# Q/K/V projection moved to split float32r operands (rounded part plus remainder), with reordered ScalarE and VectorE prologue work and an earlier GpSimd split of step 1's row maxima

A Trainium2 kernel in raw Bass, reviewed for correctness before it was run.

## The reference

~~~python
import numpy as np
import jax
import jax.numpy as jnp
def _softmax(x, axis=-1):
    return jax.nn.softmax(x, axis=axis)
def _gelu(x):
    return jax.nn.gelu(x, approximate=True)
def _silu(x):
    return jax.nn.silu(x)
def _sigmoid(x):
    return jax.nn.sigmoid(x)
def _layernorm(x, axis=-1, eps=1e-05):
    m = jnp.mean(x, axis=axis, keepdims=True)
    v = jnp.var(x, axis=axis, keepdims=True)
    return (x - m) / jnp.sqrt(v + eps)
def _scatter_add(tgt, idx, src, axis=0):
    return tgt.at[idx].add(src)
def _segment_sum(src, seg, n):
    return jax.ops.segment_sum(src, seg, n)
kernel_name = 'mk_prb_d1_jaxref_r8_bd78e9'
def setup_inputs(seed: int=0):
    np.random.seed(seed)
    _w = jnp.asarray
    def _L0_attn_setup():
        import jax, jax.numpy as jnp
        import numpy as np
        D_MODEL = 256
        N_QUERY = 4
        N_HEAD = 8
        D_HEAD = D_MODEL // (N_QUERY * N_HEAD)
        D_KV = D_HEAD * N_HEAD
        BATCH, SEQ = (2, 256)
        key = jax.random.key(seed)
        ks = jax.random.split(key, 5)
        w_scale = 1.0 / np.sqrt(D_MODEL).astype(np.float32)
        x = jax.random.normal(ks[0], (BATCH, SEQ, D_MODEL), jnp.float32)
        Wq = jax.random.normal(ks[1], (D_MODEL, D_MODEL), jnp.float32) * w_scale
        Wk = jax.random.normal(ks[2], (D_KV, D_MODEL), jnp.float32) * w_scale
        Wv = jax.random.normal(ks[3], (D_KV, D_MODEL), jnp.float32) * w_scale
        memory = jax.random.normal(ks[4], (D_KV, D_KV), jnp.float32) * 0.02
        memory_norm = jnp.ones((D_KV, 1), jnp.float32)
        memory_weight = jnp.ones((1,), jnp.float32)
        return dict(x=x, Wq=Wq, Wk=Wk, Wv=Wv, memory=memory, memory_norm=memory_norm, memory_weight=memory_weight)
    _L0_attn_in = _L0_attn_setup()
    def _L0_ffn_setup():
        import jax, jax.numpy as jnp
        import numpy as np
        B, S, H = (4, 256, 256)
        INTER = 512
        E = 8
        TOPK = 2
        SHARED_I = INTER * 2
        def moe_forward(hidden_states, router_w, w1, w2, w_gate, w_up, w_down):
            b, s, h = hidden_states.shape
            x = hidden_states.reshape(-1, h)
            T = x.shape[0]
            logits = x @ router_w
            top_logits, top_indices = jax.lax.top_k(logits, TOPK)
            scores = jax.nn.softmax(top_logits, axis=-1)
            flat_idx = top_indices.reshape(-1)
            sorted_pos = jnp.argsort(flat_idx, stable=True)
            permuted = x[sorted_pos // TOPK]
            expert_ids = flat_idx[sorted_pos]
            out = jnp.zeros((T * TOPK, h), x.dtype)
            for e in range(E):
                mask = (expert_ids == e)[:, None]
                f1 = permuted * mask @ w1[e]
                g, u = jnp.split(f1, 2, axis=-1)
                act = jax.nn.silu(g) * u
                out = out + jnp.where(mask, act @ w2[e], 0.0)
            unperm = jnp.zeros_like(out).at[sorted_pos].set(out)
            combined = (unperm.reshape(T, TOPK, h) * scores[..., None]).sum(axis=1)
            shared = jax.nn.silu(x @ w_gate) * (x @ w_up) @ w_down
            return (combined + shared).reshape(b, s, h)
        key = jax.random.key(seed)
        ks = jax.random.split(key, 7)
        s = 0.02
        return {'hidden_states': jax.random.normal(ks[0], (B, S, H), jnp.float32), 'router_w': jax.random.normal(ks[1], (H, E), jnp.float32) * s, 'w1': jax.random.normal(ks[2], (E, H, 2 * INTER), jnp.float32) * s, 'w2': jax.random.normal(ks[3], (E, INTER, H), jnp.float32) * s, 'w_gate': jax.random.normal(ks[4], (H, SHARED_I), jnp.float32) * s, 'w_up': jax.random.normal(ks[5], (H, SHARED_I), jnp.float32) * s, 'w_down': jax.random.normal(ks[6], (SHARED_I, H), jnp.float32) * s}
    _L0_ffn_in = _L0_ffn_setup()
    _d = {'L0_attn_x': _L0_attn_in['x'], 'L0_attn_Wq': _L0_attn_in['Wq'], 'L0_attn_Wk': _L0_attn_in['Wk'], 'L0_attn_Wv': _L0_attn_in['Wv'], 'L0_attn_memory': _L0_attn_in['memory'], 'L0_attn_memory_norm': _L0_attn_in['memory_norm'], 'L0_attn_memory_weight': _L0_attn_in['memory_weight'], 'L0_ffn_router_w': _L0_ffn_in['router_w'], 'L0_ffn_w1': _L0_ffn_in['w1'], 'L0_ffn_w2': _L0_ffn_in['w2'], 'L0_ffn_w_gate': _L0_ffn_in['w_gate'], 'L0_ffn_w_up': _L0_ffn_in['w_up'], 'L0_ffn_w_down': _L0_ffn_in['w_down']}
    _x0 = _d['L0_attn_x']
    _d['L0_attn_x'] = jax.random.normal(jax.random.fold_in(jax.random.key(seed), 1), (4, 512, 256), dtype=_x0.dtype)
    del _x0
    return _d
def reference(L0_attn_x, L0_attn_Wq, L0_attn_Wk, L0_attn_Wv, L0_attn_memory, L0_attn_memory_norm, L0_attn_memory_weight, L0_ffn_router_w, L0_ffn_w1, L0_ffn_w2, L0_ffn_w_gate, L0_ffn_w_up, L0_ffn_w_down):
    def _L0_attn_ref(x, Wq, Wk, Wv, memory, memory_norm, memory_weight):
        import jax, jax.numpy as jnp
        import numpy as np
        D_MODEL = 256
        N_QUERY = 4
        N_HEAD = 8
        D_HEAD = D_MODEL // (N_QUERY * N_HEAD)
        D_KV = D_HEAD * N_HEAD
        BATCH, SEQ = (2, 256)
        b, s, d = x.shape
        q = x @ Wq.T
        k = x @ Wk.T
        v = x @ Wv.T
        qh = q.reshape(b, s, N_QUERY, N_HEAD, D_HEAD)
        kh = k.reshape(b, s, N_HEAD, D_HEAD)
        vh = v.reshape(b, s, N_HEAD, D_HEAD)
        scale = np.float32(1.0 / np.sqrt(np.float32(D_HEAD)))
        scores = jnp.einsum('bsqhd,bthd->bqhst', qh, kh) * scale
        probs = jax.nn.softmax(scores, axis=-1)
        a_dot = jnp.einsum('bqhst,bthd->bsqhd', probs, vh)
        a_dot = a_dot.reshape(b, s, N_QUERY * N_HEAD, D_HEAD)
        sigma_q = jax.nn.elu(q.reshape(b, s, N_QUERY, D_KV))
        a_mem = sigma_q @ memory / (sigma_q @ memory_norm)
        a_mem = a_mem.reshape(b, s, N_QUERY * N_HEAD, D_HEAD)
        w = jax.nn.sigmoid(memory_weight)
        out = a_dot * (1.0 - w) + a_mem * w
        return out.reshape(b, s, D_MODEL)
    def _L0_ffn_ref(hidden_states, router_w, w1, w2, w_gate, w_up, w_down):
        import jax, jax.numpy as jnp
        import numpy as np
        B, S, H = (4, 256, 256)
        INTER = 512
        E = 8
        TOPK = 2
        SHARED_I = INTER * 2
        def moe_forward(hidden_states, router_w, w1, w2, w_gate, w_up, w_down):
            b, s, h = hidden_states.shape
            x = hidden_states.reshape(-1, h)
            T = x.shape[0]
            logits = x @ router_w
            top_logits, top_indices = jax.lax.top_k(logits, TOPK)
            scores = jax.nn.softmax(top_logits, axis=-1)
            flat_idx = top_indices.reshape(-1)
            sorted_pos = jnp.argsort(flat_idx, stable=True)
            permuted = x[sorted_pos // TOPK]
            expert_ids = flat_idx[sorted_pos]
            out = jnp.zeros((T * TOPK, h), x.dtype)
            for e in range(E):
                mask = (expert_ids == e)[:, None]
                f1 = permuted * mask @ w1[e]
                g, u = jnp.split(f1, 2, axis=-1)
                act = jax.nn.silu(g) * u
                out = out + jnp.where(mask, act @ w2[e], 0.0)
            unperm = jnp.zeros_like(out).at[sorted_pos].set(out)
            combined = (unperm.reshape(T, TOPK, h) * scores[..., None]).sum(axis=1)
            shared = jax.nn.silu(x @ w_gate) * (x @ w_up) @ w_down
            return (combined + shared).reshape(b, s, h)
        return moe_forward(hidden_states, router_w, w1, w2, w_gate, w_up, w_down)
    x = L0_attn_x
    xn = _layernorm(x, axis=-1)
    x = x + _L0_attn_ref(xn, L0_attn_Wq, L0_attn_Wk, L0_attn_Wv, L0_attn_memory, L0_attn_memory_norm, L0_attn_memory_weight) + _L0_ffn_ref(xn, L0_ffn_router_w, L0_ffn_w1, L0_ffn_w2, L0_ffn_w_gate, L0_ffn_w_up, L0_ffn_w_down)
    return x
_drawn_inputs = setup_inputs
def setup_inputs(seed=0):
    import zlib
    import numpy as np
    out = dict(_drawn_inputs(seed))
    spreads = {'L0_attn_memory_norm': (1.0, 0.2)}
    factors = {'L0_ffn_router_w': 4.749,
     'L0_ffn_w1': 4.095,
     'L0_ffn_w2': 4.101,
     'L0_attn_Wk': 4.227,
     'L0_attn_Wv': 3.893,
     'L0_ffn_w_gate': 3.361,
     'L0_ffn_w_up': 3.315,
     'L0_ffn_w_down': 3.316}
    for name, (base, spread) in spreads.items():
        noise = np.random.default_rng([zlib.crc32(name.encode()), seed]).standard_normal(out[name].shape)
        drawn = base * np.exp(spread * noise) if base else spread * noise
        out[name] = jnp.asarray(drawn.astype(out[name].dtype))
    for name, factor in factors.items():
        out[name] = (out[name] * factor).astype(out[name].dtype)
    return out
~~~

## The kernel before

This version passed the check below.

Parts that the change does not touch are left out, as marked.

~~~python
from contextlib import ExitStack
import numpy as np
import concourse.bass as bass
from concourse import mybir
F32 = mybir.dt.float32
BF16 = mybir.dt.bfloat16
F32R = mybir.dt.float32r
I32 = mybir.dt.int32
U32 = mybir.dt.uint32
ALU = mybir.AluOpType
ACT = mybir.ActivationFunctionType
X_AXIS = mybir.AxisListType.X
P = 128
def wait(eng, sem, value):
    if isinstance(value, int) and value <= 0:
        return
    eng.wait_ge(sem, value)
def build(nc, x, wqT, wkT, wvT, memory, memory_norm, memory_weight, router_w, w1, w2, w_gate, w_up, w_down, out):
    BATCH, SEQ, D = x.shape
    T = BATCH * SEQ
    NT = T // P
    KD = D // P
    DKV = wkT.shape[1]
    DH = 8
    H = DKV // DH
    G = D // DKV
    ST = SEQ // P
    STEPS = BATCH * H
    E, _, F2 = w1.shape
    F = F2 // 2
    FS = w_gate.shape[1]
    TOPK = 2
    TILES = (T * TOPK + E * (P - 1)) // P
    SLOTS = TILES * P
    SCALE = float(np.float32(1.0 / np.sqrt(np.float32(DH))))
    EPS = 1e-5
    Q_PART = (0, 0, 1, 1, 0, 2)
    K_PART = (0, 1, 0, 1, 2, 0)
    NC = len(Q_PART)
    R = NC * DH
    RM = R + 3
    HALF = 64
    PAIR = G // 2
    MEMW = DKV + 1
    assert (D, DKV, H, G, ST, E, F, FS, TILES) == (256, 64, 8, 4, 4, 8, 512, 1024, 39)
    q_stacks = nc.dram_tensor("q_stacks", [G, H, R, T], BF16, kind="Internal").ap()
    k_stacks = nc.dram_tensor("k_stacks", [H, R, T], BF16, kind="Internal").ap()
    slot_x = nc.dram_tensor("slot_x", [SLOTS, D], F32, kind="Internal").ap()
    slot_y = nc.dram_tensor("slot_y", [SLOTS, D], F32, kind="Internal").ap()
    x_rows = x.rearrange("b s d -> (b s) d")
    out_rows = out.rearrange("b s d -> (b s) d")
    with ExitStack() as ctx:
        def sb(name, shape, dt=F32):
            return ctx.enter_context(nc.sbuf_tensor(name, shape, dt))
        def sem(name):
            return ctx.enter_context(nc.semaphore(name))
        ps = ctx.enter_context(nc.psum_tensor("ps", [P, 8, 512], F32))
        acc = sb("acc", [P, NT, D])
        xn = sb("xn", [P, NT, D])
        xnT = sb("xnT", [P, KD, T])
        with nc.sbuf_tensor("split", [P, 24576], F32R) as split:
            pass
        big = sb("big", [P, 24576])
        with nc.sbuf_tensor("att_r", [P, 9216], F32R) as att_r:
# ... lines 65 to 103 left out
        oT_sb = sb("oT_sb", [P, 2, 32, DH + 1])
        otmp = sb("otmp", [P, 2, 32, DH])
        e_x = sb("e_x", [P, 2, D])
        rank, total, run_a, run_b = [big[:, 22288 + 256 * n:22544 + 256 * n].rearrange("p (w e) -> p w e", e=E)
                                     for n in range(4)]
        gt = big[:, 23312:23440].rearrange("p (e c) -> p e c", e=E)
        le = big[:, 23440:23440 + TILES * E].rearrange("p (j e) -> p j e", e=E)
        qf = big[:, 0:4096].rearrange("p (m t) -> p m t", m=KD)
        qr = big[:, 4096:8192].rearrange("p (m t) -> p m t", m=KD)
        qc = [big[:, 8192 + 2048 * n:8192 + 2048 * (n + 1)].bitcast(BF16).rearrange("p (m t) -> p m t", m=KD)
              for n in range(3)]
        kv = big[:, 14336:16384]
        kf = kv[0:DKV, :]
        kr = big[0:DKV, 16384:18432]
        qe = big[:, 14336:18432].rearrange("p (m t) -> p m t", m=KD)
        kc = [big[0:DKV, 18432 + 1024 * n:18432 + 1024 * (n + 1)].bitcast(BF16) for n in range(3)]
        wq_sb = big[:, 21504:22016].rearrange("p (k n) -> p k n", k=KD)
        wkv_sb = big[:, 22016:22272].rearrange("p (k n) -> p k n", k=KD)
        mtmp = big[:, 4096:6144].rearrange("p (a d) -> p a d", a=8)
        w1_sb = big[:, 0:16384].rearrange("p (e k n) -> p e k n", e=E, k=KD)
        w2_sb = big[:, 16384:24576].rearrange("p (e k n) -> p e k n", e=E, k=F // P)
        probs = att[:, 0:4096].rearrange("p (a g s) -> p a g s", a=2, g=G)
        q_st = [att[:, c:c + 512].bitcast(BF16).rearrange("p (g s) -> p g s", g=PAIR)
                for c in (6144, 6656, 7168, 4096)]
        k_st = [att[:, c:c + 256].bitcast(BF16) for c in (8192, 8448, 8704, 4608)]
        wg_sb = att[:, 0:2048].rearrange("p (k n) -> p k n", k=KD)
        wu_sb = att[:, 2048:4096].rearrange("p (k n) -> p k n", k=KD)
        wd_sb = att[:, 4096:6144].rearrange("p (k n) -> p k n", k=FS // P)
        sh_silu = att[:, 6144:7168].rearrange("p (a n) -> p a n", a=2)
        late_silu = att[:, 0:1024].rearrange("p (a n) -> p a n", a=2)
        sh_h = att[:, 7168:8192].rearrange("p (a n) -> p a n", a=2)
        silu_buf = [sh_silu, xnT[:, :, 0:512]]
        h_buf = [sh_h, o_sb]
        wg_late = att[:, 6912:8960].rearrange("p (k n) -> p k n", k=KD)
        wu_late = xnT[:, :, 0:FS]
        wd_late = [v_all[:, 4 * f:4 * f + 4, :].rearrange("p c n -> p (c n)") for f in range(4)] + \
                  [o_sb[:, f // 2, D * (f % 2):D * (f % 2 + 1)] for f in range(4)]
        w_hi, w_lo = [[split[:, 1536 * f + 768 * n:1536 * f + 768 * (n + 1)] for f in range(FS // P)] for n in range(2)]
        x_hi, x_lo = [split[:, 12288 + 2048 * n:14336 + 2048 * n].rearrange("p (k n) -> p k n", k=KD) for n in range(2)]
        h_hi, h_lo = [[split[:, 16384 + 1536 * a + 512 * n:16896 + 1536 * a + 512 * n] for n in range(3)]
                      for a in range(2)]
        h_full = [att[:, 1024 + 512 * n:1536 + 512 * n] for n in range(3)]
# ... lines 146 to 156 left out
        x_loaded = [sem(f"x_loaded{n}") for n in range(4)]
        proj_loaded = sem("proj_loaded")
        small_loaded = sem("small_loaded")
        mem_loaded = sem("mem_loaded")
        mem_zero = sem("mem_zero")
        router_zero = sem("router_zero")
        ident_zero = sem("ident_zero")
        ident_ready = sem("ident_ready")
        eye_ready = sem("eye_ready")
        consts_ready = sem("consts_ready")
        slots_cleared = sem("slots_cleared")
        dve_step = sem("dve_step")
        act_step = sem("act_step")
        pool_step = sem("pool_step")
        var_ready = sem("var_ready")
        sd_ready = sem("sd_ready")
        xn_ready = sem("xn_ready")
        xT_in_psum = sem("xT_in_psum")
        xT_copied = sem("xT_copied")
        lT_in_psum = sem("lT_in_psum")
        lT_copied = sem("lT_copied")
        logits_in_psum = sem("logits_in_psum")
        logits_copied = sem("logits_copied")
        v_in_psum = sem("v_in_psum")
        v_copied = sem("v_copied")
        qk_in_psum = sem("qk_in_psum")
        qk_copied = sem("qk_copied")
        part_hi = sem("part_hi")
        residual = sem("residual")
        part_mid = sem("part_mid")
        part_lo = sem("part_lo")
        stacks_written = sem("stacks_written")
        q_min = sem("q_min")
        q_elu_parts = sem("q_elu_parts")
        sigma_ready = sem("sigma_ready")
        mem_in_psum = sem("mem_in_psum")
        mem_used = sem("mem_used")
        mem_added = sem("mem_added")
# ... lines 195 to 258 left out
        NF = FS // P
        RING = (4, 5, 7)
        TURNS, MAX_AT, OUT_AT = 18, 4, 13
        def turn_of(u):
            return u + (u >= MAX_AT) + (u >= OUT_AT - 1)
        UNITS = ((0, 2), (2, 5), (5, 8), (8, 12))
# ... lines 265 to 274 left out
        FIRST = 2 * NF
        LAST = 2 * NF
        HIDDEN = {2: range(0, 2), 3: range(2, 4), 4: range(4, 7), 5: range(7, 10), 6: range(10, 13), 7: range(13, 16)}
        NLOOP = STEPS // 4
        PAIRS = STEPS // 2
        @block.sync
        def _(sp):
            for n in range(4):
                sp.dma_start(acc[:, 4 * n:4 * n + 4, :],
                             x_rows[512 * n:512 * (n + 1), :].rearrange("(c p) d -> p c d", p=P))\
                  .then_inc(x_loaded[n], 16)
            sp.dma_start(wkv_sb[:, :, 0:DKV], wkT.rearrange("(k p) n -> p k n", p=P)).then_inc(proj_loaded, 16)
            sp.dma_start(wq_sb, wqT.rearrange("(k p) n -> p k n", p=P)).then_inc(proj_loaded, 16)
            sp.dma_start(wkv_sb[:, :, DKV:2 * DKV], wvT.rearrange("(k p) n -> p k n", p=P)).then_inc(proj_loaded, 16)
            sp.wait_ge(router_zero, 1)
            sp.dma_start(router[:, :, 0:E], router_w.rearrange("(k p) n -> p k n", p=P)).then_inc(proj_loaded, 16)
            sp.dma_start(wg_sb, w_gate.rearrange("(k p) n -> p k n", p=P)).then_inc(shw_loaded, 16)
            sp.dma_start(wu_sb, w_up.rearrange("(k p) n -> p k n", p=P)).then_inc(shw_loaded, 16)
# ... lines 293 to 307 left out
            for part, done in ((0, part_hi), (1, part_mid), (2, part_lo)):
                sp.wait_ge(done, 1)
                for c in range(NC):
                    if K_PART[c] == part:
                        sp.dma_start(k_stacks[:, DH * c:DH * (c + 1), :], kc[part][:, :]).then_inc(stacks_written, 16)
            for part, done in ((0, part_hi), (1, part_mid), (2, part_lo)):
                for m in range(KD):
# ... lines 315 to 386 left out
        def _(pool):
            count = [0]
            def link(ins):
                count[0] += 1
                ins.then_inc(pool_step, 1)
                pool.wait_ge(pool_step, count[0])
            pool.memset(ident[:, :], 0.0).then_inc(ident_zero, 1)
            pool.wait_ge(ident_zero, 1)
# ... lines 395 to 411 left out
            pool.affine_select(out=before[:, :], in_=ones[:, 0:P], compare_op=ALU.is_gt, fill=0.0,
                               base=0, pattern=[[1, P]], channel_multiplier=-1).then_inc(consts_ready, 1)
            def scatter(first, count):
                for n in range(first, first + count):
                    pool.indirect_dma_start(
                        out=slot_x, out_offset=bass.IndirectOffsetOnAxis(ap=slot[:, n:n + 1], axis=0),
                        in_=xn[:, n % NT, :], in_offset=None).then_inc(scattered, 16)
            pool.wait_ge(v_copied, 2)
            def stage_v(i, b, h, s):
                wait(pool, pv_done, ST * (i - 1))
                first = (DH + 1) * (s % 2)
                pool.tensor_copy(v_head[:, s % 2, :, first:first + DH],
                                 v_all[:, bass.ds(b * ST, ST), bass.ds(h * DH, DH)]).then_inc(v_head_ready, 1)
            def split_max(i, s):
                a = s % 2
                whole, rest = [m.rearrange("p (half v) -> p half v", half=2) for m in (smax[:, a, :], max_rest[:, :])]
# ... lines 428 to 431 left out
                wait(pool, maxT_in_psum, i - 1)
                pool.tensor_tensor(hi, whole, nothing, ALU.subtract).then_inc(m_hi, 1)
                pool.wait_ge(m_hi, i + 1)
                pool.tensor_tensor(rest, whole, hi, ALU.subtract).then_inc(m_res, 1)
                pool.wait_ge(m_res, i + 1)
                pool.tensor_tensor(mid, rest, nothing, ALU.subtract).then_inc(m_mid, 1)
                pool.wait_ge(m_mid, i + 1)
                pool.tensor_tensor(lo, rest, mid, ALU.subtract).then_inc(m_ready, 1)
            def add_o(pair, a, b, h):
                pool.wait_ge(rden_scaled, pair + 1)
                pool.tensor_tensor(otmp[:, a, :, :], oT_sb[:, a, :, 0:DH],
                                   rden[:, a, :].unsqueeze(2).to_broadcast([P, 32, DH]), ALU.mult).then_inc(o_ready, 1)
                pool.wait_ge(o_ready, pair + 1)
                place = acc[:, bass.ds(b * ST, ST), :].rearrange("p t (g c) -> p t g c", g=G)[
                    :, :, :, bass.ds(h * DH, 2 * DH)]
                pool.tensor_tensor(place, place,
                                   otmp[:, a, :, :].rearrange("p (t g two) d -> p t g (two d)", t=ST, g=G),
                                   ALU.add).then_inc(o_added, 1)
            split_max(0, 0)
            stage_v(0, 0, 0, 0)
            pool.wait_ge(s_add, 2 * 4)
            for n in range(NT // 2):
                pool.wait_ge(mem_used, n + 1)
                place = acc[:, 2 * n:2 * n + 2, :]
                pool.tensor_tensor(place, place, mtmp[:, 2 * (n % 4):2 * (n % 4) + 2, :], ALU.add)\
                    .then_inc(mem_added, 1)
            pool.wait_ge(mem_added, NT // 2)
            pool.wait_ge(routed, 1)
            pool.wait_ge(slots_cleared, 16)
            SCATTERS = {1: (0, 5), 2: (5, 5), 3: (10, 5), 4: (15, 5), 5: (20, 4), 6: (24, 4), 7: (28, 4)}
            def steps(blk, b, h0, first=False):
                for s in range(4):
                    i = blk * 4 + s
                    if not (first and s == 0):
                        split_max(i, s)
                        stage_v(i, b, h0 + s, s)
                    if isinstance(i, int) and 1 <= i < 8:
                        scatter(*SCATTERS[i])
                    if s == 1 and not first:
                        add_o(blk * 2 - 1, 1, b if h0 == 4 else b - 1, (h0 - 2) % H)
                    if s == 3:
                        add_o(blk * 2, 0, b, h0)
            steps(0, 0, 0, first=True)
            steps(1, 0, 4)
            with pool.Fori(1, BATCH) as b:
                steps(b * 2, b, 0)
                steps(b * 2 + 1, b, 4)
            add_o(PAIRS - 1, 1, BATCH - 1, H - 2)
            for a in range(2):
                pool.wait_ge(y_stored[a], 16 * ((TILES + 1 - a) // 2))
            for n in range(NT // 4):
                wait(pool, s_mix, 8 * (n - 1))
                for c in range(4):
# ... lines 485 to 488 left out
                            in_offset=bass.IndirectOffsetOnAxis(ap=slot[:, w:w + 1], axis=0)).then_inc(gathered[n % 2], 16)
        @block.scalar
        def _(act):
            def sqrt_var(n):
                act.wait_ge(var_ready, n + 1)
                act.activation(sd[:, 4 * n:4 * n + 4], meanvar[:, 4 * n:4 * n + 4, 1], ACT.Sqrt).then_inc(sd_ready, 1)
            def copy_xT(n):
                act.wait_ge(xT_in_psum, n + 1)
                act.activation(xnT[:, n % 2, 512 * (n // 2):512 * (n // 2 + 1)], ps[:, n % 4, :], ACT.Copy)\
                   .then_inc(xT_copied, 1)
            def copy_qk(u):
                n, part = divmod(u, 3)
                act.wait_ge(qk_in_psum, u + 1)
                if part == 0:
                    ins = act.activation(kv[:, 512 * n:512 * (n + 1)], ps[:, 4 + u % 4, :], ACT.Copy)
                else:
                    ins = act.activation(qf[:, part - 1, 512 * n:512 * (n + 1)], ps[:, 4 + u % 4, :], ACT.Copy)
                ins.then_inc(qk_copied, 1)
            for n in range(4):
                sqrt_var(n)
                copy_xT(2 * n)
                copy_xT(2 * n + 1)
                if n > 0:
                    for u in range(*UNITS[n - 1]):
                        copy_qk(u)
            for u in range(*UNITS[3]):
                copy_qk(u)
            act.wait_ge(lT_in_psum, 1)
            act.activation(o_sb[:, 0, :], ps[:, 1, :], ACT.Copy).then_inc(lT_copied, 1)
            for half, bank in enumerate((0, 3)):
                act.wait_ge(v_in_psum, half + 1)
                act.activation(v_all[:, 8 * half:8 * half + 8, :].rearrange("p c n -> p (c n)"), ps[:, bank, :],
                               ACT.Copy).then_inc(v_copied, 1)
            act.wait_ge(qk_copied, 12)
            act.activation(kc[0], kf, ACT.Copy).then_inc(part_hi, 1)
            act.wait_ge(small_loaded, 16)
            act.activation(mixw[:, 1:2], mixw[:, 0:1], ACT.Exp, scale=-1.0).then_inc(mix_exp, 1)
            act.wait_ge(gap_ready, 1)
# ... lines 527 to 531 left out
            def q_hi(m):
                act.activation(qc[0][:, m, :], qf[:, m, :], ACT.Copy).then_inc(part_hi, 1)
            def k_mid():
                act.wait_ge(residual, 1)
                act.activation(kc[1], kr, ACT.Copy).then_inc(part_mid, 1)
            def q_mid(m):
                act.wait_ge(residual, 2 + m)
                act.activation(qc[1][:, m, :], qr[:, m, :], ACT.Copy).then_inc(part_mid, 1)
            def q_tanh():
                act.wait_ge(q_elu_parts, 1)
# ... lines 542 to 553 left out
            def negate_max(i, s, pairs):
                act.wait_ge(maxT_in_psum, i + 1)
                wait(act, m_loaded[s % 2], pairs * 32)
                act.activation(neg_parts[:, s % 2, :], ps[0:48, RING[MAX_AT % 3], 0:P], ACT.Copy, scale=-1.0)\
                   .then_inc(negm_ready, 1)
            def evacuate_o(pair, a):
                act.wait_ge(pv_done, 2 * ST * (pair + 1))
                wait(act, oT_in_psum, pair - 1)
                act.activation(o_sb[:, a, :], ps[:, 6, :], ACT.Copy).then_inc(o_copied, 1)
            def copy_oT(pair, a):
                act.wait_ge(oT_in_psum, pair + 1)
                wait(act, o_ready, pair - 1)
                act.activation(oT_sb[:, a, :, :].rearrange("p (w two) n -> p w (two n)", two=2),
                               ps[:, RING[OUT_AT % 3], :].rearrange("p (w n) -> p w n", n=32)[:, :, 0:2 * (DH + 1)],
                               ACT.Copy).then_inc(oT_copied, 1)
            def copy_ex(j, a):
                act.wait_ge(exT_in_psum, j + 1)
                wait(act, up_done, (j - 1) * 2)
                place = e_xT0 if isinstance(j, int) and j == 0 else e_x_hi[a]
                act.activation(place, ps[:, 2, 0:D].rearrange("p (k n) -> p k n", k=KD), ACT.Copy)\
                   .then_inc(exT_ready, 1)
            def round_w1(j, a):
                e = act.value_load(expert[0:1, bass.ds(j, 1)], min_val=0, max_val=E - 1)
                wait(act, up_done, (j - 1) * 2)
                for k in range(KD):
                    act.activation(e_w_hi[a][:, k, :], w1_sb[:, bass.ds(e, 1), k, :].rearrange("p o n -> p (o n)"),
                                   ACT.Copy).then_inc(ew_hi_ready, 1)
            def exps(blk, s, first=False, last=False):
                i = blk * 4 + s
                for u in range(16):
                    t, g = divmod(u, G)
                    if u == 4 and not last:
                        negate_max(i + 1, s + 1, blk * 2 + (s + 1) // 2)
                    if u == 7 and last:
# ... lines 588 to 602 left out
            LATE = {-4: (4, 5), -3: (6,), -2: (7,), -1: ()}
# ... lines 604 to 630 left out
            def split_x(n):
                act.activation(x_hi[:, :, 512 * n:512 * (n + 1)], xnT[:, :, 512 * (n + 2):512 * (n + 3)], ACT.Copy)\
                   .then_inc(x_hi_ready, 1)
            def split_w(f):
                act.activation(w_hi[f][:, 0:256].rearrange("p (k n) -> p k n", k=KD),
                               wg_late[:, :, P * f:P * (f + 1)], ACT.Copy)
                act.activation(w_hi[f][:, 256:512].rearrange("p (k n) -> p k n", k=KD),
                               wu_late[:, :, P * f:P * (f + 1)], ACT.Copy)
                act.activation(w_hi[f][:, 512:768], wd_late[f], ACT.Copy).then_inc(w_hi_ready, 1)
            def silu_g(j, a):
                act.wait_ge(up_done, j * 2 + 1)
                wait(act, h_ready, j - 1)
                act.activation(e_silu[:, a, :], ps[:, 4 * a, :], ACT.Silu).then_inc(silu_done, 1)
            def copy_y(j, pair, a):
                act.wait_ge(y_in_psum, j + 1)
                wait(act, y_stored[a], pair * 16)
                act.activation(e_y[:, a, :], ps[:, 6 + a, 0:D], ACT.Copy).then_inc(y_ready, 1)
            def tile(j, pair, a):
                if live(j + 1) and not (isinstance(j, int) and j == 0):
                    round_w1(j + 1, 1 - a)
                if live(j - 3):
# ... lines 652 to 654 left out
                if isinstance(j, int) and j == TILES - 1:
                    load_gate()
                if live(j + 1) and not (isinstance(j, int) and j == 0):
                    copy_ex(j + 1, 1 - a)
                if isinstance(j, int) and j == TILES + 1:
# ... lines 660 to 669 left out
            for m in range(LAST):
                act.wait_ge(s_up, 2 * (FIRST + m) + 1)
                act.wait_ge(s_h, FIRST + max(m - 1, 0))
                act.activation(late_silu[:, m % 2, :], ps[:, m % 2, :], ACT.Silu).then_inc(s_silu, 1)
                if m == 2:
                    split_x(1)
                if m + 2 < NF:
                    split_w(m + 2)
                act.wait_ge(s_h, FIRST + m + 1)
                wait(act, s_hused, FIRST + m - 2 if m > 2 else 0)
                act.activation(h_hi[m % 3], h_full[m % 3], ACT.Copy).then_inc(h_hi_ready, 1)
        @block.vector
        def _(dve):
            count = [0]
            def link(ins):
                count[0] += 1
                ins.then_inc(dve_step, 1)
                dve.wait_ge(dve_step, count[0])
            for n in range(4):
                tiles = range(4 * n, 4 * n + 4)
                part = slice(4 * n, 4 * n + 4)
                dve.wait_ge(x_loaded[n], 16)
                for c in tiles:
                    last = dve.bn_stats(stats[:, c, :], acc[:, c, :])
                link(last)
                for c in tiles:
                    last = dve.bn_aggr(meanvar[:, c, :], stats[:, c, :])
                link(last)
                dve.tensor_scalar_add(meanvar[:, part, 1], meanvar[:, part, 1], EPS).then_inc(var_ready, 1)
                dve.wait_ge(sd_ready, n + 1)
                link(dve.reciprocal(rstd[:, part], sd[:, part]))
                link(dve.tensor_tensor(sd[:, part], rstd[:, part], rstd[:, part], ALU.mult))
                link(dve.tensor_tensor(sd[:, part], sd[:, part], meanvar[:, part, 1], ALU.mult))
                link(dve.tensor_scalar(sd[:, part], sd[:, part], -0.5, 1.5, ALU.mult, ALU.add))
                link(dve.tensor_tensor(rstd[:, part], rstd[:, part], sd[:, part], ALU.mult))
                for c in tiles:
                    dve.tensor_scalar(xn[:, c, :], acc[:, c, :], meanvar[:, c, 0:1], rstd[:, c:c + 1],
                                      ALU.subtract, ALU.mult).then_inc(xn_ready, 1)
            dve.wait_ge(logits_in_psum, 1)
            dve.tensor_copy(logits[:, :, :].rearrange("p (g t) e -> p g t e", g=4),
                            ps[:, 2, :].rearrange("p (t g e) -> p g t e", t=4, g=4)[:, :, :, 0:E])\
               .then_inc(logits_copied, 1)
            dve.wait_ge(logits_copied, 1)
            for c in range(NT):
                last = dve.max(top[:, c, :], logits[:, c, :])
            link(last)
            for c in range(NT):
                last = dve.max_index(topi[:, c, :], top[:, c, :], logits[:, c, :])
            link(last)
            dve.tensor_tensor(score[:, 1, :], top[:, :, 1], top[:, :, 0], ALU.subtract).then_inc(gap_ready, 1)
            link(dve.tensor_copy(choice[:, :, :], topi[:, :, 0:TOPK].rearrange("p c k -> p k c")))
            dve.wait_ge(consts_ready, 1)
            W = TOPK * NT
            dve.tensor_tensor(onehot[:, :, :],
                              choice[:, :, :].rearrange("p k c -> p (k c)").unsqueeze(2).to_broadcast([P, W, E]),
                              iota_e[:, :].unsqueeze(1).to_broadcast([P, W, E]), ALU.is_equal)\
               .then_inc(onehot_ready, 1)
            def res(n, f, r, c):
                dve.wait_ge(part_hi, n)
                dve.tensor_tensor(r, f, c, ALU.subtract).then_inc(residual, 1)
            def low(n, r, c, out_part):
                dve.wait_ge(part_mid, n)
                dve.wait_ge(residual, n)
                dve.tensor_tensor(out_part, r, c, ALU.subtract).then_inc(part_lo, 1)
            def elu_min():
                dve.wait_ge(part_lo, 3)
# ... lines 736 to 775 left out
            def find_slots():
                link(dve.tensor_tensor(expert_tmp[:, :], expert_sum[:, :], tiles_e[:, :], ALU.subtract))
                link(dve.tensor_tensor(chunk_tmp, chunk_sum, total, ALU.subtract))
                link(dve.tensor_tensor(rank, rank, chunk_tmp, ALU.add))
                link(dve.scalar_tensor_tensor(chunk_tmp, expert_tmp[:, :].unsqueeze(1).to_broadcast([P, W, E]),
# ... lines 781 to 793 left out
            def shared_h(n, f):
# ... lines 795 to 797 left out
                dve.tensor_tensor(h_buf[n][:, f % 2, :], silu_buf[n][:, f % 2, :],
                                  ps[:, 1 if n == 1 else 2 + f % 2, :], ALU.mult).then_inc(s_h, 1)
            def row_of(c):
                return acc[:, bass.ds(c, 1), :].rearrange("p o d -> p (o d)")
# ... lines 802 to 853 left out
            def rest_w1(j, a, k):
# ... lines 855 to 859 left out
                else:
                    dve.wait_ge(ew_hi_ready, (j - 2) * 2 + (k + 1))
                dve.tensor_tensor(e_w_lo[a][:, k, :], w, e_w_hi[a][:, k, :], ALU.subtract).then_inc(ew_lo_ready, 1)
            def rest_x(j, a):
                dve.wait_ge(exT_ready, j + 1)
                dve.tensor_tensor(e_x_lo[a], ps[:, 2, 0:D].rearrange("p (k n) -> p k n", k=KD), e_x_hi[a],
                                  ALU.subtract).then_inc(ex_lo_ready, 1)
            def finish_o(pair, a):
                dve.wait_ge(oT_copied, pair + 1)
# ... lines 869 to 872 left out
                dve.tensor_scalar_mul(rden[:, a, :], rden[:, a, :], mixw[:, 3:4]).then_inc(rden_scaled, 1)
            def step(blk, s, first=False, ahead=True):
                i = blk * 4 + s
                for v in range(8):
# ... lines 877 to 903 left out
            def tile(j, pair, a):
                ahead = live(j + 1) and not (isinstance(j, int) and j == 0)
                if ahead:
                    for k in range(KD):
# ... lines 908 to 914 left out
            def low_x(n):
                dve.wait_ge(x_hi_ready, n + 1)
                dve.tensor_tensor(x_lo[:, :, 512 * n:512 * (n + 1)], xnT[:, :, 512 * (n + 2):512 * (n + 3)],
                                  x_hi[:, :, 512 * n:512 * (n + 1)], ALU.subtract).then_inc(x_lo_ready, 1)
            def low_w(f):
                dve.wait_ge(w_hi_ready, f + 1)
                for part, w in ((0, wg_late), (256, wu_late)):
                    dve.tensor_tensor(w_lo[f][:, part:part + 256].rearrange("p (k n) -> p k n", k=KD),
                                      w[:, :, P * f:P * (f + 1)],
                                      w_hi[f][:, part:part + 256].rearrange("p (k n) -> p k n", k=KD), ALU.subtract)
                dve.tensor_tensor(w_lo[f][:, 512:768], wd_late[f], w_hi[f][:, 512:768], ALU.subtract)\
                   .then_inc(w_lo_ready, 1)
            over_tiles(dve, tile)
# ... lines 928 to 939 left out
            MIXES = {3: (0, 0), 4: (0, 1), 5: (1, 0), 6: (1, 1), 10: (2, 0), 11: (2, 1), 12: (3, 0), 13: (3, 1)}
# ... lines 941 to 943 left out
            for m in range(LAST):
                dve.wait_ge(s_silu, FIRST + m + 1)
                dve.wait_ge(s_up, 2 * (FIRST + m) + 2)
                wait(dve, s_hused, FIRST + m - 2 if m > 2 else 0)
                dve.tensor_tensor(h_full[m % 3], late_silu[:, m % 2, :], ps[:, 2 + m % 2, :], ALU.mult).then_inc(s_h, 1)
                if m == 2:
                    low_x(1)
                dve.wait_ge(h_hi_ready, m + 1)
                dve.tensor_tensor(h_lo[m % 3], h_full[m % 3], h_hi[m % 3], ALU.subtract).then_inc(h_lo_ready, 1)
                if m + 2 < NF:
                    low_w(m + 2)
                if m == NF + 1:
                    add_shared(2)
                if m in MIXES:
                    mix(*MIXES[m])
            dve.wait_ge(s_mix, NT * TOPK)
            add_shared(3)
        @block.tensor
        def _(pe):
            pe.wait_ge(ident_ready, 1)
            pe.wait_ge(eye_ready, 1)
            def transpose_xn(g):
                for c in range(4):
                    pe.wait_ge(xn_ready, 4 * g + c + 1)
                    for m in range(KD):
                        n = 2 * g + m
                        if n >= 4 and c == 0:
                            pe.wait_ge(xT_copied, n - 3)
                        ins = pe.transpose(ps[:, n % 4, P * c:P * (c + 1)], xn[:, 4 * g + c, P * m:P * (m + 1)],
                                           ident[:, :])
                        if c == 3:
                            ins.then_inc(xT_in_psum, 1)
            def project_qk(u):
                n, part = divmod(u, 3)
                pe.wait_ge(xT_copied, 2 * n + 2)
                wait(pe, qk_copied, u - 3)
                for k in range(KD):
                    tokens = xnT[:, k, 512 * n:512 * (n + 1)]
                    if part == 0:
                        last = pe.matmul(ps[:, 4 + u % 4, :], wkv_sb[:, k, :], tokens,
                                         start=k == 0, stop=k == KD - 1)
                    else:
                        last = pe.matmul(ps[:, 4 + u % 4, :], wq_sb[:, k, P * (part - 1):P * part], tokens,
                                         start=k == 0, stop=k == KD - 1)
                last.then_inc(qk_in_psum, 1)
            for n in range(4):
                transpose_xn(n)
                if n == 0:
                    pe.wait_ge(proj_loaded, 64)
                for u in range(*UNITS[n]):
                    project_qk(u)
            for k in range(KD):
                for g in range(4):
                    last = pe.matmul(ps[32 * g:32 * (g + 1), 1, :], router[:, k, :], xnT[:, k, 512 * g:512 * (g + 1)],
                                     start=k == 0, stop=k == KD - 1)
            last.then_inc(lT_in_psum, 1)
            pe.wait_ge(qk_copied, 10)
            for c in range(NT):
                last = pe.transpose(ps[:, 3 * (c // 8), DKV * (c % 8):DKV * (c % 8 + 1)],
                                    kv[DKV:2 * DKV, P * c:P * (c + 1)], ident[DKV:2 * DKV, DKV:2 * DKV])
                if c % 8 == 7:
                    last.then_inc(v_in_psum, 1)
            pe.wait_ge(lT_copied, 1)
            for t in range(4):
                last = pe.transpose(ps[:, 2, P * t:P * (t + 1)], o_sb[:, 0, P * t:P * (t + 1)], ident[:, :])
            last.then_inc(logits_in_psum, 1)
            def shared_down(n, f, tiles=()):
                pe.wait_ge(s_h, n * NF + (f + 1))
                if f == 0:
                    wait(pe, s_add, n * 4)
# ... lines 1014 to 1019 left out
            def shared_up(n, f, w, bank, tiles=()):
                for k in range(KD):
                    last = pe.matmul(ps[:, bank, :], w[:, k, P * f:P * (f + 1)], xnT[:, k, 512 * n:512 * (n + 1)],
                                     start=k == 0, stop=k == KD - 1)
                last.then_inc(s_up, 1)
# ... lines 1025 to 1043 left out
            def shared_group(n):
                for f in range(NF):
                    tiles = HIDDEN.get(f, ()) if n == 1 else ()
                    if n == 0:
                        wait(pe, s_h, max(f - 1, 0))
                        banks = f % 2, 2 + f % 2
                    else:
                        pe.wait_ge(s_h, n * NF + f)
                        banks = 0, 1
# ... lines 1053 to 1065 left out
            W = TOPK * NT
# ... lines 1067 to 1140 left out
            def up(j, a):
# ... lines 1142 to 1144 left out
                for n in range(2):
# ... lines 1146 to 1149 left out
                    last.then_inc(up_done, 1)
            def step(blk, s, first=False, ahead=True, last=False):
                i = blk * 4 + s
                pair = blk * 2 + s // 2
# ... lines 1154 to 1225 left out
            def split_up(m):
                n, f = m // NF, m % NF
                tokens = slice(512 * n, 512 * (n + 1))
                wait(pe, s_h, FIRST + m - 1 if m > 1 else 0)
                for w in range(2):
                    for count, (weights, xs, w_sem, x_sem) in enumerate((
                            (w_hi[f], x_hi, w_hi_ready, x_hi_ready), (w_hi[f], x_lo, w_hi_ready, x_lo_ready),
                            (w_lo[f], x_hi, w_lo_ready, x_hi_ready))):
                        pe.wait_ge(w_sem, f + 1)
                        pe.wait_ge(x_sem, n + 1)
                        for k in range(KD):
                            part = P * (KD * w + k)
# ... lines 1238 to 1260 left out
def kernel(L0_attn_x, L0_attn_Wq, L0_attn_Wk, L0_attn_Wv, L0_attn_memory, L0_attn_memory_norm, L0_attn_memory_weight,
# ... lines 1262 to 1272 left out
    args = [nc.dram_tensor(name, a.shape, mybir.dt.from_np(a.dtype), kind="ExternalInput").ap()
            for name, a in arrays.items()]
    out = nc.dram_tensor("out", arrays["x"].shape, F32, kind="ExternalOutput").ap()
# ... lines 1276 to 1279 left out
~~~

## The change

The projection's fp32 matmuls are replaced by three float32r passes: high weights by high tokens, low by high, and high by low. ScalarE rounds the weights and the transposed tokens into `pw_hi` and `p_hi`, and VectorE forms the remainders `pw_lo` and `p_lo`. These parts sit in columns of `split` that are idle at that time, with two token buffers. Exact `xnT` is still produced for the router and the shared expert, and GpSimd splits the maxima of step 1 before its memory additions so that the first attention step does not wait.

~~~diff
--- before.py
+++ after.py
@@ -118,8 +118,11 @@
         qe = big[:, 14336:18432].rearrange("p (m t) -> p m t", m=KD)
         kc = [big[0:DKV, 18432 + 1024 * n:18432 + 1024 * (n + 1)].bitcast(BF16) for n in range(3)]
         wq_sb = big[:, 21504:22016].rearrange("p (k n) -> p k n", k=KD)
         wkv_sb = big[:, 22016:22272].rearrange("p (k n) -> p k n", k=KD)
+        p_hi, p_lo = [[split[:, 4096 + 2048 * a + 1024 * n:5120 + 2048 * a + 1024 * n]
+                       .rearrange("p (k n) -> p k n", k=KD) for a in range(2)] for n in range(2)]
+        pw_hi, pw_lo = [split[:, 8192 + 768 * n:8960 + 768 * n].rearrange("p (k n) -> p k n", k=KD) for n in range(2)]
         mtmp = big[:, 4096:6144].rearrange("p (a d) -> p a d", a=8)
         w1_sb = big[:, 0:16384].rearrange("p (e k n) -> p e k n", e=E, k=KD)
         w2_sb = big[:, 16384:24576].rearrange("p (e k n) -> p e k n", e=E, k=F // P)
         probs = att[:, 0:4096].rearrange("p (a g s) -> p a g s", a=2, g=G)
@@ -172,8 +175,12 @@
         sd_ready = sem("sd_ready")
         xn_ready = sem("xn_ready")
         xT_in_psum = sem("xT_in_psum")
         xT_copied = sem("xT_copied")
+        pw_hi_ready = sem("pw_hi_ready")
+        pw_lo_ready = sem("pw_lo_ready")
+        p_hi_ready = sem("p_hi_ready")
+        p_lo_ready = sem("p_lo_ready")
         lT_in_psum = sem("lT_in_psum")
         lT_copied = sem("lT_copied")
         logits_in_psum = sem("logits_in_psum")
         logits_copied = sem("logits_copied")
@@ -448,8 +455,9 @@
                                    otmp[:, a, :, :].rearrange("p (t g two) d -> p t g (two d)", t=ST, g=G),
                                    ALU.add).then_inc(o_added, 1)
             split_max(0, 0)
             stage_v(0, 0, 0, 0)
+            split_max(1, 1)
             pool.wait_ge(s_add, 2 * 4)
             for n in range(NT // 2):
                 pool.wait_ge(mem_used, n + 1)
                 place = acc[:, 2 * n:2 * n + 2, :]
@@ -461,10 +469,11 @@
             SCATTERS = {1: (0, 5), 2: (5, 5), 3: (10, 5), 4: (15, 5), 5: (20, 4), 6: (24, 4), 7: (28, 4)}
             def steps(blk, b, h0, first=False):
                 for s in range(4):
                     i = blk * 4 + s
+                    if not (first and s < 2):
+                        split_max(i, s)
                     if not (first and s == 0):
-                        split_max(i, s)
                         stage_v(i, b, h0 + s, s)
                     if isinstance(i, int) and 1 <= i < 8:
                         scatter(*SCATTERS[i])
                     if s == 1 and not first:
@@ -503,10 +512,22 @@
                     ins = act.activation(kv[:, 512 * n:512 * (n + 1)], ps[:, 4 + u % 4, :], ACT.Copy)
                 else:
                     ins = act.activation(qf[:, part - 1, 512 * n:512 * (n + 1)], ps[:, 4 + u % 4, :], ACT.Copy)
                 ins.then_inc(qk_copied, 1)
+            def round_xT(n):
+                act.wait_ge(xT_in_psum, n + 1)
+                if n >= 4:
+                    act.wait_ge(qk_in_psum, UNITS[n // 2 - 2][1])
+                act.activation(p_hi[n // 2 % 2][:, n % 2, :], ps[:, n % 4, :], ACT.Copy).then_inc(p_hi_ready, 1)
+            sqrt_var(0)
+            act.wait_ge(proj_loaded, 64)
+            act.activation(pw_hi[:, :, 0:2 * P], wq_sb, ACT.Copy)
+            act.activation(pw_hi[:, :, 2 * P:3 * P], wkv_sb, ACT.Copy).then_inc(pw_hi_ready, 1)
             for n in range(4):
-                sqrt_var(n)
+                if n < 3:
+                    sqrt_var(n + 1)
+                round_xT(2 * n)
+                round_xT(2 * n + 1)
                 copy_xT(2 * n)
                 copy_xT(2 * n + 1)
                 if n > 0:
                     for u in range(*UNITS[n - 1]):
@@ -684,8 +705,13 @@
             def link(ins):
                 count[0] += 1
                 ins.then_inc(dve_step, 1)
                 dve.wait_ge(dve_step, count[0])
+            def rest_of_xT(n):
+                for m in (2 * n, 2 * n + 1):
+                    dve.wait_ge(p_hi_ready, m + 1)
+                    dve.tensor_tensor(p_lo[n % 2][:, m % 2, :], ps[:, m % 4, :], p_hi[n % 2][:, m % 2, :], ALU.subtract)\
+                       .then_inc(p_lo_ready, 1)
             for n in range(4):
                 tiles = range(4 * n, 4 * n + 4)
                 part = slice(4 * n, 4 * n + 4)
                 dve.wait_ge(x_loaded[n], 16)
@@ -704,8 +730,16 @@
                 link(dve.tensor_tensor(rstd[:, part], rstd[:, part], sd[:, part], ALU.mult))
                 for c in tiles:
                     dve.tensor_scalar(xn[:, c, :], acc[:, c, :], meanvar[:, c, 0:1], rstd[:, c:c + 1],
                                       ALU.subtract, ALU.mult).then_inc(xn_ready, 1)
+                if n == 0:
+                    dve.wait_ge(pw_hi_ready, 1)
+                    dve.tensor_tensor(pw_lo[:, :, 0:2 * P], wq_sb, pw_hi[:, :, 0:2 * P], ALU.subtract)
+                    dve.tensor_tensor(pw_lo[:, :, 2 * P:3 * P], wkv_sb, pw_hi[:, :, 2 * P:3 * P], ALU.subtract)\
+                       .then_inc(pw_lo_ready, 1)
+                else:
+                    rest_of_xT(n - 1)
+            rest_of_xT(3)
             dve.wait_ge(logits_in_psum, 1)
             dve.tensor_copy(logits[:, :, :].rearrange("p (g t) e -> p g t e", g=4),
                             ps[:, 2, :].rearrange("p (t g e) -> p g t e", t=4, g=4)[:, :, :, 0:E])\
                .then_inc(logits_copied, 1)
@@ -968,31 +1002,32 @@
                     for m in range(KD):
                         n = 2 * g + m
                         if n >= 4 and c == 0:
                             pe.wait_ge(xT_copied, n - 3)
+                            pe.wait_ge(p_lo_ready, n - 3)
                         ins = pe.transpose(ps[:, n % 4, P * c:P * (c + 1)], xn[:, 4 * g + c, P * m:P * (m + 1)],
                                            ident[:, :])
                         if c == 3:
                             ins.then_inc(xT_in_psum, 1)
             def project_qk(u):
                 n, part = divmod(u, 3)
-                pe.wait_ge(xT_copied, 2 * n + 2)
                 wait(pe, qk_copied, u - 3)
-                for k in range(KD):
-                    tokens = xnT[:, k, 512 * n:512 * (n + 1)]
-                    if part == 0:
-                        last = pe.matmul(ps[:, 4 + u % 4, :], wkv_sb[:, k, :], tokens,
-                                         start=k == 0, stop=k == KD - 1)
-                    else:
-                        last = pe.matmul(ps[:, 4 + u % 4, :], wq_sb[:, k, P * (part - 1):P * part], tokens,
-                                         start=k == 0, stop=k == KD - 1)
+                column = 2 * P if part == 0 else P * (part - 1)
+                for count, (ws, w_sem, xs, x_sem) in enumerate((
+                        (pw_hi, pw_hi_ready, p_hi, p_hi_ready), (pw_lo, pw_lo_ready, p_hi, p_hi_ready),
+                        (pw_hi, pw_hi_ready, p_lo, p_lo_ready))):
+                    pe.wait_ge(w_sem, 1)
+                    pe.wait_ge(x_sem, 2 * n + 2)
+                    for k in range(KD):
+                        last = pe.matmul(ps[:, 4 + u % 4, :], ws[:, k, column:column + P], xs[n % 2][:, k, :],
+                                         start=count == 0 and k == 0, stop=count == 2 and k == KD - 1)
                 last.then_inc(qk_in_psum, 1)
             for n in range(4):
                 transpose_xn(n)
-                if n == 0:
-                    pe.wait_ge(proj_loaded, 64)
                 for u in range(*UNITS[n]):
                     project_qk(u)
+            pe.wait_ge(proj_loaded, 64)
+            pe.wait_ge(xT_copied, 8)
             for k in range(KD):
                 for g in range(4):
                     last = pe.matmul(ps[32 * g:32 * (g + 1), 1, :], router[:, k, :], xnT[:, k, 512 * g:512 * (g + 1)],
                                      start=k == 0, stop=k == KD - 1)
~~~

## The check

The check is the build for the chip, then a run in the instruction-level simulator with its race detector on. The run must end, and the outputs must be finite and agree with the reference within bounds. The ways it can end:

A. it passes
B. a data race: two accesses to the same memory (SBUF, PSUM or DRAM) that nothing orders, a PSUM bank conflict among them
C. a semaphore race: a wait that different increments can meet, or an increment or clear that is not ordered with a wait and can change what the wait sees
D. deadlock or hang: instructions wait on each other for ever, whether the build finds the cycle, the simulator stops, or the run times out
E. NaN or inf turns up in an output or on the way
F. wrong values: finite, but they differ from the reference by more than the check allows
G. a read of memory that was never written or still holds another tile's data, or an access out of bounds
H. the build refuses the kernel: no space, an operand or instruction that the hardware rules do not allow, or a check of the builder such as low-precision accumulation
I. the chip stops the program with an error

## The review, before the run

**Layout.** `p_hi`/`p_lo` fill columns 4096–8192 and `pw_hi`/`pw_lo` fill 8192–9728. They do not overlap `qf` (0–4096), `kv` (14336 up) or `wq_sb`/`wkv_sb` (21504–22272). They alias `qr`, `mtmp`, `qc[0]` and `w1_sb`. ScalarE passes `act.wait_ge(qk_copied, 12)` before `q_hi`, so every projection read is done first. VectorE's `res` follows through `part_hi`. Safe.

**Weights.** `proj_loaded` reaches 4×16 = 64 before ScalarE reads. `pw_hi_ready` and `pw_lo_ready` are each incremented once, on the second of two in-order instructions; `split_w` and `low_w` already increment on the last of theirs. Safe.

**Token buffer reuse.** Group 0 feeds units 0, 1 and 2, but `UNITS[n // 2 - 2][1]` gives only 2 for n=4, where 3 would be needed. The other wait covers it. `xT_in_psum >= 5` comes from group 2's transposes, which PE issues after units 2–4, and PE completes in order. For n=6 the wait is 5; unit 5 likewise precedes group 3's transposes. `p_lo` inherits this order through `p_hi_ready`. Fragile but ordered.

**PE rewriting banks 0–3.** `xT_copied, n - 3` and `p_lo_ready, n - 3` cover all three readers. The router, V and logits writes follow `xT_copied >= 8`, and unit 9 already waited for `p_lo_ready >= 8`. Safe.

**Progress of the prologue.**
- `sqrt_var(n + 1)` precedes the rounding of group n, so VectorE can finish group n+1 and then run `rest_of_xT(n)`.
- Units 0 and 1 need `p_lo_ready >= 2`, produced in VectorE trip 1, which needs no PE result from group 1.
- Unit 4 needs one `qk_copied`, unit 7 needs 4 and unit 11 needs 8. ScalarE supplies 2, 5 and 8 in time.

No cycle.

**Readers of the transposed tokens in PSUM: least trust.** ScalarE reads each bank twice, in the order `round_xT(2n)`, `round_xT(2n+1)`, `copy_xT(2n)`, `copy_xT(2n+1)`. VectorE reads the same bank in `rest_of_xT`, held only by `dve.wait_ge(p_hi_ready, m + 1)`. That orders it after `round_xT(m)`, but nothing orders it against `copy_xT(m)` on the same `ps[:, m % 4, :]`.

The Trainium skill's "PSUM — Partial Sum Buffer" says that ScalarE and VectorE may not touch one bank and quadrant together, reads against reads included, and that colliding reads return wrong data.

The last group makes overlap likely. `rest_of_xT(3)` is waiting when `p_hi_ready` reaches 7. VectorE then reads bank 2 for about (120+512)/0.96 ≈ 660 ns. ScalarE spends about (172+512)/1.2 ≈ 570 ns on bank 3 in `round_xT(7)` and then starts `copy_xT(6)` on bank 2. Bank 3 meets the same pattern next. Waiting on `xT_copied`, or subtracting from `xnT`, would order the pair. The visible older code keeps the two engines on separate banks or orders them, as `rest_x` does after `copy_ex`. Whether the detector counts two reads is the main uncertainty.

**GpSimd.** `split_max(1, 1)` runs once, and `if not (first and s < 2)` removes the old call, so the `m_*` counts still match. It now precedes the `mem_used` loop. `mtmp` holds only four pairs, so if VectorE finished its memory tiles before step 1's maxima, the two engines would block each other. That order is in lines left out. Separate `ahead` and `last` flags suggest that maxima run two steps ahead, so they belong to the prologue.

**Numerics.** One start at `count == 0 and k == 0` and one stop per bank. Only low×low is dropped, as in `split_up`. The division by `sigma_q @ memory_norm` amplifies error, but the loss should stay near fp32 level.

**Build.** The operand types and shapes repeat existing uses; four more semaphores and no new SBUF.

Chances: A 0.34, B 0.46, C 0.01, D 0.10, E 0.01, F 0.04, G 0.01, H 0.02, I 0.01.

Forecast: B

## The result

The version failed with a data race.

~~~text
PsumBankConflict: PSUM bank conflict (core 0): DVE READ(ps) and the earlier Activation READ(ps) both use PSUM bank 0, partitions 0-31, and nothing orders them: the earlier instruction is Activation instruction #7 and engine DVE is only synchronized with Activation instructions through #5. Two engines may not access one 2048-byte PSUM bank within the same 32-partition quadrant at the same time, reads included and whether or not their bytes overlap (here partitions 0-127 on Activation and 0-127 on DVE): the bank is one single-ported RAM per partition and the hardware does not arbitrate. On trn2 the NEFF runs to completion and NRT reports TRAINIUM_NC_ERROR_TYPE_PSUM_COLLISION (NRT_EXEC_COMPLETED_WITH_ERR, code 1004), a colliding read can return corrupted data and a colliding Activation or DVE write is mostly dropped; measured for every pairing of a PE write, an Activation read or write and a DVE read or write in one block, clean across quadrants and across banks. Order the two with a semaphore wait, or put them on different banks. (neuron-cc's scheduler fences such pairs, in a pass concourse does not run; Tile serializes the accesses to each PSUM bank.)
Prior Instruction I-1142 : ACT Activation wait:S[xT_in_psum]>=1 out=[dt.float32@xnT_set:[[4096, 128], [1, 512]]] in=[dt.float32@ps_set:[[4096, 128], [1, 512]], 0, 1, 0] func=ActivationFunctionType.Copy  update:S[xT_copied]++1
Current Instruction I-2534 : DVE TensorTensor wait:S[p_hi_ready]>=1 out=[dt.float32r@split_set+5120:[[24576, 128], [1, 512]]] in=[dt.float32@ps_set:[[4096, 128], [1, 512]], dt.float32r@split_set+4096:[[24576, 128], [1, 512]]] op=AluOpType.subtract  update:S[p_lo_ready]++1
~~~

## The repair

A later version passed the same check. Against the failing version:

~~~diff
--- before.py
+++ after.py
@@ -702,21 +702,21 @@
         @block.vector
         def _(dve):
             count = [0]
             def link(ins):
                 count[0] += 1
                 ins.then_inc(dve_step, 1)
                 dve.wait_ge(dve_step, count[0])
             def rest_of_xT(n):
                 for m in (2 * n, 2 * n + 1):
-                    dve.wait_ge(p_hi_ready, m + 1)
-                    dve.tensor_tensor(p_lo[n % 2][:, m % 2, :], ps[:, m % 4, :], p_hi[n % 2][:, m % 2, :], ALU.subtract)\
-                       .then_inc(p_lo_ready, 1)
+                    dve.wait_ge(xT_copied, m + 1)
+                    dve.tensor_tensor(p_lo[n % 2][:, m % 2, :], xnT[:, m % 2, 512 * n:512 * (n + 1)],
+                                      p_hi[n % 2][:, m % 2, :], ALU.subtract).then_inc(p_lo_ready, 1)
             for n in range(4):
                 tiles = range(4 * n, 4 * n + 4)
                 part = slice(4 * n, 4 * n + 4)
                 dve.wait_ge(x_loaded[n], 16)
                 for c in tiles:
                     last = dve.bn_stats(stats[:, c, :], acc[:, c, :])
                 link(last)
                 for c in tiles:
                     last = dve.bn_aggr(meanvar[:, c, :], stats[:, c, :])
@@ -997,19 +997,18 @@
             pe.wait_ge(ident_ready, 1)
             pe.wait_ge(eye_ready, 1)
             def transpose_xn(g):
                 for c in range(4):
                     pe.wait_ge(xn_ready, 4 * g + c + 1)
                     for m in range(KD):
                         n = 2 * g + m
                         if n >= 4 and c == 0:
                             pe.wait_ge(xT_copied, n - 3)
-                            pe.wait_ge(p_lo_ready, n - 3)
                         ins = pe.transpose(ps[:, n % 4, P * c:P * (c + 1)], xn[:, 4 * g + c, P * m:P * (m + 1)],
                                            ident[:, :])
                         if c == 3:
                             ins.then_inc(xT_in_psum, 1)
             def project_qk(u):
                 n, part = divmod(u, 3)
                 wait(pe, qk_copied, u - 3)
                 column = 2 * P if part == 0 else P * (part - 1)
                 for count, (ws, w_sem, xs, x_sem) in enumerate((
~~~

## Which parts matter

Each of these was run through the same check:

- only the part of the repair at lines 711 to 713 (from `dve.wait_ge(p_hi_ready, m + 1)`) of the failing version: passed the check
- only the part of the repair at lines 1006 to 1006 (from `pe.wait_ge(p_lo_ready, n - 3)`) of the failing version: failed with a data race, as before

## Why

The fault is in `rest_of_xT`. VectorE waits with `dve.wait_ge(p_hi_ready, m + 1)` and then reads `ps[:, m % 4, :]`. That semaphore is raised by `round_xT(m)`, but ScalarE reads the same bank a second time later, in `copy_xT(m)`. Nothing orders that second read against VectorE's read.

ScalarE's first activations in code order are:

1. `sqrt_var(0)`
2. the `wq_sb` rounding into `pw_hi`
3. the `wkv_sb` rounding into `pw_hi`
4. `sqrt_var(1)`
5. `round_xT(0)`, which raises `p_hi_ready` to 1
6. `round_xT(1)`
7. `copy_xT(0)`, which raises `xT_copied` to 1
8. `copy_xT(1)`

VectorE reaches `rest_of_xT(0)` in trip n = 1 of its loop. It has waited for `sd_ready` to reach 2, which is activation 4. For m = 0 it then waits for `p_hi_ready` to reach 1, which is activation 5.

This fits the message: VectorE is "only synchronized with Activation instructions through #5", and the earlier reader is "Activation instruction #7". The operands agree. The prior instruction waits for `xT_in_psum` >= 1 and writes the start of `xnT` from the start of `ps`, so it is `copy_xT(0)`. The current one writes `split_set+5120`, which is `p_lo[0]` with m = 0 (4096 + 1024). Both read bank 0.

The same gap exists for every other m. For m = 1 the wait reaches activation 6, while `copy_xT(1)` is activation 8. In groups 1 and 2 `sqrt_var(n + 1)` also stands before the copies of group n, and in group 3 VectorE has no further `sd_ready` wait, so its `sd_ready` waits do not cover those copies. The tool stopped at the first pair.

The part of the repair at lines 711 to 713 removes the fault. Run alone, it passed. VectorE now waits for `xT_copied` >= m + 1 and takes its minuend from `xnT[:, m % 2, 512 * n:512 * (n + 1)]`, which `copy_xT(m)` has just written. VectorE no longer reads these banks here, so the only remaining reader of the transposed tokens in PSUM is ScalarE, whose two reads follow each other on one engine. The wait also covers `p_hi`, because `round_xT(m)` precedes `copy_xT(m)` on ScalarE. This is a cure: the conflicting access is gone.

The removal of `pe.wait_ge(p_lo_ready, n - 3)` is clean-up. Run alone, it failed with the same race. After the repair that wait guards no reader of PSUM. It was already implied before: `project_qk(0)` waits for `p_lo_ready` >= 2 ahead of the group 2 transposes, and `project_qk(3)` waits for >= 4 ahead of the group 3 transposes. These cover the values 1 to 4 that the line asks for.

Keeping the PSUM operand and only changing the wait to `xT_copied` should also order the two reads. That was not run. The evidence does not settle whether the two reads overlapped in simulated time; the message says only that nothing orders them.

## On a chip

Yes, it could do harm whenever the two reads overlap in time. The Trainium skill's "PSUM — Partial Sum Buffer" reports that ScalarE and VectorE reads of one bank and quadrant raise `PSUM_COLLISION` and mostly return wrong data, while the run still completes with status 1004. Wrong data here would go into `p_lo` or `xnT`; whether the reads overlap in this kernel on a chip was not run.

## The review in hindsight

The review was right, in letter and in cause. The deciding step was listing ScalarE's two reads per bank in code order and comparing them with the one semaphore VectorE waits on: "nothing orders it against `copy_xT(m)` on the same `ps[:, m % 4, :]`".

One step was not needed, and one sentence is loose. It built its timing case on the last group ("The last group makes overlap likely"), although the first group already lacks the order, and the tool reported m = 0. Counting ScalarE's activations up to `copy_xT(0)` would have named that pair without any timing.

Its remedy, "Waiting on `xT_copied`, or subtracting from `xnT`, would order the pair", is loose. Reading `xnT` under the old `p_hi_ready` wait would leave VectorE unordered against `copy_xT(m)` writing it. The repair does both together.

The deadlock it feared from the moved `split_max(1, 1)` did not occur: the repair leaves that move in place and passes.

## What to carry to other kernels

When a change adds a second reader of a PSUM bank on another engine, list every access to that bank on both engines, reads included, and check that a semaphore orders each pair. A semaphore raised by the first of two reads says nothing about the second. If one engine already copies the bank to SBUF, let the other wait for that copy's semaphore and read the copy, and check that nothing overwrites the copy before that read ends. Judge the order from the waits rather than from estimated durations.
